# A change to a kernel

A Trainium2 kernel in raw Bass. Each change is traced through the code before it is run; then its result is given, and at the end why.

## The inputs

From the reference program:

~~~python
kernel_name = 'mk_macaron_d1_jaxref_r4_6b8d65'
~~~

The reference program's inputs, by name, type and shape:

~~~text
L0_attn_x: float32 [2, 2048, 256]
L0_attn_wq: float32 [16, 256, 16]
L0_attn_bq: float32 [16, 1, 16]
L0_attn_wk: float32 [16, 256, 16]
L0_attn_bk: float32 [16, 1, 16]
L0_attn_wv: float32 [16, 256, 16]
L0_attn_bv: float32 [16, 1, 16]
L0_attn_wo: float32 [256, 256]
L0_attn_bo: float32 [256]
L0_ffn_k0: bool [512, 1024]
L0_ffn_k1: bool [1024, 1024]
L0_ffn_k2: bool [1024, 256]
L0_ffn_s0: float32 []
L0_ffn_s1: float32 []
L0_ffn_s2: float32 []
~~~

## The kernel

This version passes the check below. Parts that the changes do not touch are left out, as marked.

~~~python
import math
from contextlib import ExitStack
from dataclasses import dataclass, replace
import concourse.bass as bass
from concourse import mybir
F32 = mybir.dt.float32
F16 = mybir.dt.float16
BF16 = mybir.dt.bfloat16
U8 = mybir.dt.uint8
U16 = mybir.dt.uint16
I32 = mybir.dt.int32
ACT = mybir.ActivationFunctionType
ALU = mybir.AluOpType
AX = mybir.AxisListType
P = 128
BANK = 512
EPS = 1e-5
@dataclass
class Step:
    kind: str
    u: int = 0
    m: int = 0
    on_act: bool = True
    lo: int = 0
    hi: int = 0
    n: int = 0
    bank: int = 0
    mm: int = 0
    act: int = 0
    dve: int = 0
# ... lines 31 to 37 stand in the diff
FILLS = {
    "turn_x": (4, (1, 1), (0, 2)),
    "l1": (4, (1, 1), (0, 2)),
    "l2": (16, (1, 1), (0, 2)),
    "l3": (32, (0, 1), (0, 1)),
    "qk": (2, (1, 1), (0, 2)),
    "gqk": (2, (1, 0), (1, 0)),
    "sq": (4, (0, 1), (0, 1)),
    "v": (4, (0, 2), (0, 2)),
    "out": (4, (0, 1), (0, 1)),
    "range": (1, (0, 5), (0, 5)),
}
class Numbers:
    def __init__(self):
        self.mm = self.act = self.dve = self.turn = 0
        self.held = [(0, 0)] * 8
    def lay(self, s, ring):
        n, helped, alone = FILLS[s.kind]
        s.lo, s.hi, s.n = 0, n, n
        s.bank = ring[self.turn % len(ring)]
        self.turn += 1
        s.free_act, s.free_dve = self.held[s.bank]
        add_act, add_dve = helped if s.on_act else alone
        self.mm, self.act, self.dve = self.mm + 1, self.act + add_act, self.dve + add_dve
        s.mm, s.act, s.dve, s.hi_dve = self.mm, self.act, self.dve, self.dve - 1
        self.held[s.bank] = (self.act if add_act else 0, self.dve if add_dve else 0)
def build(nc, x, wq, bq, wk, bk, wv, bv, wo_t, bo, k0, k1, k2, s0, s1, s2, out):
# ... lines 65 to 78 left out
    assert qblocks == 4 and kd == 2 and hd == 16 and heads == 16 and batches == 2
    ACT0_SCALE = 64.0
    ACT1_SCALE = 1.0 / 16.0
    SAFE_SCORE = 60.0
    score_scale = float(hd) ** -0.5
    SAFE_NORMS = 0.98 * SAFE_SCORE * 2.0 / score_scale
    QK_SCALE = 1024.0
    RING = 4
    PROBS = 16
    GROUP = 4
    STEP_BANKS = 2 * GROUP
    groups = batches * qblocks * heads // GROUP
# ... lines 91 to 96 stand in the diff
    def projections(u):
        return [Step("qk", u, n) for n in range(2 * kd)] + [Step("v", u, m) for m in range(2)]
    def norm_turn(kind, u):
        steps = [Step("norm", u, kind), Step("xn", u, kind)]
        if kind == 1 or u:
            steps += [Step("split", u, kind), Step("flip", u, kind)]
        return steps
    def turns(kind, u):
        return [Step(kind, u, k) for k in range(kd)]
    def from_attention(u):
        return ([Step("fetch", u, half) for half in range(kd)],
                [Step("heads", u, c) for c in range(kd * tpb)], [Step("out", u, m) for m in range(2)])
    def layers(u, ahead, behind):
        steps, divide, project = [], [], []
        after = behind is not None and behind < blocks
        if after:
            steps += norm_turn(1, behind)
        elif behind == blocks:
            steps.append(Step("peak"))
        if ahead is not None:
            if ahead >= blocks:
                fetch, divide, project = from_attention(ahead)
                steps += fetch
        early = after and behind % qblocks == qblocks - 1
        first = 4 if u < blocks else 2
        for m in range(kh):
            if m == 2 and ahead is not None and ahead < blocks:
                steps += norm_turn(0, ahead)
            if early and m == first:
                steps.append(Step("merge", behind))
            if early and m == first + 2:
                steps += projections(behind)
                if behind == qblocks - 1:
                    steps.append(Step("stage"))
            if early and m == first + 4:
                steps.append(Step("sq", behind))
            last = u == 2 * blocks - 2
            if project and m == (kh - 3 if last else kh - 2):
                steps += project + norm_turn(2, ahead)
            if last and m == 0:
                steps += divide[:tpb]
            steps.append(Step("l2", u, m))
            if last and m == 1:
                steps += divide[tpb:]
            if not last and m in (1, 3):
                steps += divide[2 * m - 2:2 * m + 2]
        if early and first + 4 == kh:
            steps.append(Step("sq", behind))
        if after and not early:
            steps.append(Step("merge", behind))
        steps += [Step("l3", u, m) for m in range(2)]
        if after and not early:
            steps += projections(behind)
        if behind == blocks:
            steps.append(Step("range", blocks - 1))
        if ahead is not None:
            steps += [Step("l1", ahead, m) for m in range(2)]
            if after and not early:
                steps.append(Step("sq", behind))
            steps += [Step("l1", ahead, m) for m in range(2, kh)]
        return steps + [Step("load", u + RING - 1)]
    side = norm_turn(0, 0) + [Step("w0", 0, 0)] + turns("turn_x", 0) + [Step("w0", 0, 1), Step("w0", 0, 2), Step("w1")]
    side += [Step("l1", 0, m) for m in range(kh)]
    for u in range(2 * blocks):
# ... lines 161 to 167 stand in the diff
    find = {}
    def lay(s, ring, on_act):
        s.on_act = on_act
        if s.kind in FILLS:
            numbers.lay(s, ring)
        find[s.kind, s.u, s.m] = s
# ... lines 174 to 184 stand in the diff
            elif s.kind in FILLS:
                columns.append(s)
            elif s.kind in LONG:
                waiting.append(s)
            else:
                lay(s, SHARED, False)
        while held and n > group_steps * (block_groups * (held[0].u - blocks) + 2 * (held[0].m + 1)):
            lay(held.pop(0), SHARED, False)
    def lay_long(most):
        def unfetched(s):
            return s.kind == "heads" and any((f.u, f.m) <= (s.u, s.m // tpb) for f in held)
# ... lines 196 to 202 stand in the diff
                bank.on_act = bank is t and t.kind in ("l1", "l2", "qk")
                numbers.lay(bank, SHARED)
# ... lines 205 to 273 stand in the diff
    lay_long(math.inf)
    if side[0].n:
        lay_pair(2 * side[0].n - side[0].hi)
# ... lines 277 to 284 stand in the diff
    for i in range(blocks):
        if i + 1 < RING:
            lay(Step("load", redo + i), WHOLE, True)
    for i in range(blocks):
        u = redo + i
        for s in norm_turn(1, u) + [Step("merge", u)] + [Step("gqk", u, n) for n in range(2 * kd)] + [
                Step("v", u, 0), Step("v", u, 1)]:
            lay(s, WHOLE, True)
        lay(Step("load", u + RING - 1), WHOLE, True)
    again_b = len(work)
    done_inputs = (numbers.mm, numbers.act, numbers.dve)
    redo_out = redo + blocks
    for i in range(blocks):
        u = redo_out + i
        fetch, divide, project = from_attention(u)
        for s in fetch + divide + project + norm_turn(2, u) + [Step("l1", u, m) for m in range(kh)] + [
                Step("l2", u, m) for m in range(kh)] + [Step("l3", u, t) for t in range(tpb // per_bank)]:
            lay(s, WHOLE, True)
        if u + RING - 1 < redo_out + blocks:
            lay(Step("load", u + RING - 1), WHOLE, True)
# ... lines 305 to 307 left out
    for s in work:
        if s.mate and s.last():
            changes_before[s.mm] = changes
            changes += 4 if s.kind == "l3" else 2
    norm_no, place, read_before, last_read = {}, {}, {}, find["l1", 0, kh - 1].mm
    for s in work:
        if s.kind == "norm":
            norm_no[s.u, s.m] = len(norm_no)
            place[s.u, s.m] = 0 if s.m == 1 or s.u == 0 else 1
            if place[s.u, s.m]:
                read_before[s.u], last_read = last_read, find["l1", s.u, kh - 1].mm
    flip_no = {(s.u, s.m): no for no, s in enumerate(s for s in work if s.kind == "flip")}
    merge_no = {u: no for no, u in enumerate(s.u for s in work if s.kind == "merge")}
    splits_before, squares_read, splits, last_qk = {}, {}, 0, None
    for s in work:
        if s.kind == "split":
            squares_read[s.u, s.m] = find["sq", last_qk, 0].mm if last_qk is not None else 0
            splits += 1
        elif s.kind == "qk" and s.last() and s.m >= 2:
            splits_before[s.u, s.m], last_qk = splits, s.u
    stores, last_norm = {}, {}
    for s in work:
        if s.kind == "l3":
# ... lines 331 to 333 left out
    def stores_until(u):
        return 32 * sum(stores.get(v, 0) for v in range(u % RING, u + 1, RING))
    with ExitStack() as ctx:
# ... lines 337 to 341 left out
        psum = ctx.enter_context(nc.psum_tensor("psum", [P, 8, BANK], F32))
# ... lines 343 to 359 left out
        prob = sb("prob", [P, PROBS, BANK], F32)
        q_st = sb("q_st", [P, 4, BANK], F16)
        k_st = sb("k_st", [P, 4, seq], F16)
# ... lines 363 to 387 left out
        raw_words = prob[:].rearrange("p s c -> p (s c)")
        n0, n1, n2 = 2 * kd * hidden // 4, kh * hidden // 4, kh * dim // 4
        assert n0 + n1 + n2 <= PROBS * BANK
# ... lines 391 to 416 left out
        mm_done, act_done, dve_done = sem("mm_done"), sem("act_done"), sem("dve_done")
        ln, ln_x, split, flipped, merged, squared, peaked, bo_added, halves = (
            sem(n) for n in ("ln", "ln_x", "split", "flipped", "merged", "squared", "peaked", "bo_added", "halves"))
        qk_sem, exp_sem, pv_sem = sem("qk"), sem("exp"), sem("pv")
        o_half, o_copied, den_inv, att_ready = sem("o_half"), sem("o_copied"), sem("den_inv"), sem("att_ready")
        g_zero, g_in, g_pe, g_max, g_mout, g_mrow, g_exp, g_pv, g_o = (
            sem(n) for n in ("g_zero", "g_in", "g_pe", "g_max", "g_mout", "g_mrow", "g_exp", "g_pv", "g_o"))
        g_out = [sem(f"g_out{n}") for n in range(2)]
        CONSTS = 6
        IDENT = 3
        FACTOR0, SCALARS = 4, 10
        WEIGHTS_IN = 16 * 10
# ... lines 429 to 435 stand in the diff
        out_factor = scal[:, 15:16]
        def pieces_out(m, n):
            return 16 * n * (2 - m % 2)
        def wait_hi(engine, s):
            if s.on_act:
                engine.wait_ge(act_done, s.act)
            else:
                engine.wait_ge(dve_done, s.hi_dve)
        def x_loads(u):
            return u // RING + 1 - (u % RING == 0)
        def load_x(u):
            i = block_of(u)
            ts = slice(i * tpb, (i + 1) * tpb)
# ... lines 449 to 457 left out
        def sp_loads():
            for t in range(0, tpb, 2):
                load_x0(sp, t)
            for n, s in enumerate((s0, s1, s2)):
# ... lines 462 to 477 left out
        def pool_constants():
# ... lines 479 to 481 left out
            pool.affine_select(out=ident[:], in_=ident[:], compare_op=ALU.not_equal, fill=1.0, base=0,
                               pattern=[[-1, P]], channel_multiplier=1).then_inc(consts, 1)
            ho = head_ones[:].rearrange("p (h e) -> p h e", e=hd // 4)
            pool.affine_select(out=ho, in_=ho, compare_op=ALU.is_ge, fill=0.0, base=0,
                               pattern=[[-hd, hpt], [0, hd // 4]], channel_multiplier=1).then_inc(consts, 1)
            pool.wait_ge(consts, 4)
            pool.affine_select(out=ho, in_=ho, compare_op=ALU.is_ge, fill=0.0, base=hd - 1,
# ... lines 489 to 495 left out
            for w in (wq_sb, wk_sb, bq_sb, bk_sb):
                pool.tensor_scalar(w[:], w[:], QK_SCALE, 0.0, ALU.mult, ALU.add).then_inc(qk_scaled, 1)
# ... lines 498 to 516 left out
        def dve_w0(m):
            cols = slice(*((0, hidden // 4), (hidden // 4, hidden // 2), (hidden // 2, hidden))[m])
# ... lines 519 to 526 left out
                dve.tensor_scalar(w1[:, k, :], k1_raw[:, k, :], scal[:, 13:14], scal[:, 14:15], ALU.mult, ALU.add
                                  ).then_inc(w1_dve, 1)
        def act_w1():
            act.wait_ge(scal_done, SCALARS)
            for k in range(0, kh, 2):
                act.wait_ge(k1_in[k // 2], 16)
                act.activation(w1[:, k, :], k1_raw[:, k, :], ACT.Identity, scale=scal[:, 13:14], bias=scal[:, 14:15]
                               ).then_inc(w1_act, 1)
        def pe_steps(steps):
            for s in steps:
# ... lines 537 to 547 stand in the diff
                    if s.m == 0:
                        pe_factors()
                        pe_turn_first()
                elif s.kind in FILLS and s.lo < s.hi:
                    pe_fill(s)
        def pe_warm_up(n):
            for _ in range(n):
                pe.matmul(psum[:, find["turn_x", 0, 0].bank, 0:P], ident[:], ident[:], start=True, stop=True)
        def pe_factors():
            pe.wait_ge(consts, IDENT)
# ... lines 558 to 568 left out
                pe.wait_ge(ln_x, t + 1)
                for k in range(kd):
                    mm = pe.transpose(psum[:, find["turn_x", 0, k].bank, t * P:(t + 1) * P], xn[:, 0, t, k * P:(k + 1) * P],
                                      ident[:])
                    if t == tpb - 1:
                        mm.then_inc(mm_done, 1)
        def pe_fill(s):
            u, m, bank = s.u, s.m, s.bank
            if s.lo == 0:
                if s.free_act:
# ... lines 579 to 586 stand in the diff
                    if u and m == 0 and j == 0:
                        pe.wait_ge(flipped, 16 * (flip_no[u, 0 if u < blocks else 2] + 1))
                    if u == 0 and m == 0 and half == 0:
                        wait_hi(pe, find["turn_x", u, k])
                        pe.wait_ge(w0_done, k + 1)
                    if u == 0 and m == kh // 2 and j < kd:
                        pe.wait_ge(w0_done, 2 * kd + k + 1)
                    if u == 0 and m == kh // 4 and half == 0:
                        pe.wait_ge(w0_done, kd + k + 1)
                    if u == 0 and m == 0 and half == 1:
                        pe.wait_ge(dve_done, find["turn_x", u, k].dve)
                    mm = pe.matmul(psum[:, bank, :], w0[:, k, m * P:(m + 1) * P], xt[:, half, k, :],
                                   start=(j == 0), stop=(j == s.n - 1))
                elif s.kind == "l2":
                    half, k = divmod(j, kh)
                    if m == 0 and half == 0:
                        wait_hi(pe, find["l1", u, k])
# ... lines 604 to 607 left out
                    if m == 0 and half == 1:
                        pe.wait_ge(dve_done, find["l1", u, k].dve)
                    mm = pe.matmul(psum[:, bank, :], w1[:, k, m * P:(m + 1) * P], (h0_hi, h0_lo)[half][:, k, :],
                                   start=(j == 0), stop=(j == s.n - 1))
                elif s.kind == "l3":
                    t, jj = divmod(j, 2 * kh)
                    half, k = divmod(jj, kh)
                    if m == 0 and t == 0 and half == 0:
                        wait_hi(pe, find["l2", u, k])
                        if u == 0:
                            pe.wait_ge(w2_done, 1)
                    if m == 0 and t == 0 and half == 1:
                        pe.wait_ge(dve_done, find["l2", u, k].dve)
# ... lines 621 to 623 left out
                elif s.kind in ("qk", "gqk"):
# ... lines 625 to 630 left out
                elif s.kind == "sq":
# ... lines 632 to 634 left out
                elif s.kind in ("v", "out"):
                    t, k = divmod(j, kd)
                    tile = m * per_bank + t
                    if s.kind == "out" and j == 0:
                        pe.wait_ge(att_ready, ready_after(u, m))
                    src, w = (at, wv_sb) if s.kind == "v" else (att_t, wo_sb)
                    mm = pe.matmul(psum[:, bank, t * dim:(t + 1) * dim], src[:, k, tile * P:(tile + 1) * P],
                                   w[:, k, :], start=(k == 0), stop=(k == kd - 1))
                elif s.kind == "range":
                    pe.wait_ge(peaked, 1)
                    mm = pe.transpose(psum[0:1, bank, 0:P], peak[:], ident[:])
            if s.last():
                mm.then_inc(mm_done, 1)
        def out_no(u):
# ... lines 649 to 655 stand in the diff
                for bank in (s, s.mate):
                    if bank.free_act:
                        pe.wait_ge(act_done, bank.free_act)
                    if bank.free_dve:
                        pe.wait_ge(dve_done, bank.free_dve)
            length = n // 2 if s.kind == "l3" else n
            for i in range(s.lo, s.hi):
                part, turned = (i // (2 * length), i // length % 2) if s.kind == "l3" else (0, i // length)
                j = i % length
                if turned and j == 0:
                    pe.wait_ge(halves, changes_before[s.mm] + 2 * (part + 1))
                term, k = divmod(j, length // 2) if s.kind in ("l1", "l2", "l3") else (0, j)
                column = part
                if s.kind in ("v", "out"):
                    column, k = divmod(j, kd)
                if not turned:
                    if s.kind == "l1" and s.m == 0 and i == 0:
                        pe.wait_ge(flipped, 16 * (flip_no[u, 0 if u < blocks else 2] + 1))
                    elif s.kind == "l2" and s.m == 0 or s.kind == "l3" and part == 0:
                        before = find["l1" if s.kind == "l2" else "l2", u, k]
                        if term == 0:
                            wait_hi(pe, before)
                        else:
                            pe.wait_ge(dve_done, before.dve)
                    elif s.kind == "qk" and s.m == 0 and i == 0:
# ... lines 681 to 684 left out
                for bank, first in ((s, 0), (s.mate, 1)):
                    r, m = (first + turned + part) % 2, bank.m
                    rows, cols = slice(64 * r, 64 * r + 64), slice(m * P, (m + 1) * P)
                    wide = slice(0, BANK)
                    if s.kind == "l1":
                        w, a = w0[rows, k, cols], xt[rows, term, k, :]
                    elif s.kind == "l2":
                        w, a = w1[rows, k, cols], (h0_hi, h0_lo)[term][rows, k, :]
                    elif s.kind == "qk":
                        w, a = (wq_sb, wk_sb)[m % 2][rows, k, m // 2 * P:(m // 2 + 1) * P], at[rows, k, :]
                    else:
                        tile = m * per_bank + column
# ... lines 697 to 740 stand in the diff
                                   v_sb[rows, b * key_tiles + t, GROUP * g4 + j, :], prob[rows, h % PROBS, :],
                                   start=(t == 0), stop=(t == key_tiles - 1))
            mm.then_inc(pv_sem, 1)
        def pe_attention(n):
            if n % group_steps == 0:
                g = n // group_steps
                pe.wait_ge(staged[g % 2], STAGE * (g // 2 + 1))
        def act_steps(steps):
# ... lines 749 to 755 stand in the diff
                    continue
                elif s.kind == "turn_x":
                    act.wait_ge(mm_done, s.mm)
                    act.wait_ge(scal_done, FACTOR0)
                    act.activation(xt[:, 0, m, :], psum[:, bank, :], ACT.Identity, scale=scal[:, 12:13]).then_inc(act_done, 1)
                elif s.kind in ("l1", "l2"):
                    hi = (h0_hi if s.kind == "l1" else h1_hi)[:, m, :]
                    act.wait_ge(mm_done, s.mm)
                    act.activation(hi, psum[:, bank, :], ACT.Relu).then_inc(act_done, 1)
                elif s.kind == "qk":
                    act.wait_ge(qk_scaled, 4)
                    act.wait_ge(mm_done, s.mm)
                    if u:
                        act.wait_ge(piece_out[m], pieces_out(m, u))
                    bias = (bq_sb, bk_sb)[m % 2][:, m // 2:m // 2 + 1]
                    act.activation(piece[:, m, 0, :], psum[:, bank, :], ACT.Identity, bias=bias).then_inc(act_done, 1)
                elif s.kind == "gqk":
                    act.wait_ge(mm_done, s.mm)
                    if u > redo:
                        act.wait_ge(piece_out[m], pieces_out(m, blocks) + 16 * (u - redo))
                    else:
# ... lines 777 to 793 stand in the diff
                if s.kind == "o":
                    dve_o(s.u)
                elif s.kind == "norm":
                    dve_norm(s)
                elif s.kind == "xn":
                    dve_xn(s)
                elif s.kind == "split":
                    dve_split(s)
                elif s.kind == "merge":
                    dve_merge(s)
# ... lines 804 to 811 left out
                elif s.kind not in FILLS or not s.last():
                    continue
                elif s.kind == "turn_x":
                    dve.wait_ge(act_done, s.act)
                    dve.scalar_tensor_tensor(xt[:, 1, m, :], psum[:, bank, :], scal[:, 12:13], xt[:, 0, m, :], ALU.mult,
                                             ALU.subtract).then_inc(dve_done, 1)
                elif s.kind in ("l1", "l2"):
                    hi, lo = (h0_hi, h0_lo) if s.kind == "l1" else (h1_hi, h1_lo)
                    if s.on_act:
                        dve.wait_ge(act_done, s.act)
                    else:
                        dve.wait_ge(mm_done, s.mm)
                        dve.tensor_scalar(hi[:, m, :], psum[:, bank, :], 0.0, None, ALU.max).then_inc(dve_done, 1)
                        dve.wait_ge(dve_done, s.hi_dve)
                    dve.scalar_tensor_tensor(lo[:, m, :], psum[:, bank, :], 0.0, hi[:, m, :], ALU.max, ALU.subtract
                                             ).then_inc(dve_done, 1)
                elif s.kind == "l3":
                    xs = x_sb[:, u % RING, m * per_bank:(m + 1) * per_bank, :].rearrange("p a b -> p (a b)")
                    dve.wait_ge(mm_done, s.mm)
                    dve.scalar_tensor_tensor(xs, psum[:, bank, :], out_factor, xs, ALU.mult, ALU.add).then_inc(dve_done, 1)
                elif s.kind == "qk":
                    bias = (bq_sb, bk_sb)[m % 2][:, m // 2:m // 2 + 1]
                    dve.wait_ge(qk_scaled, 4)
                    if s.on_act:
                        dve.wait_ge(act_done, s.act)
                    else:
                        dve.wait_ge(mm_done, s.mm)
                        dve.wait_ge(piece_out[m], pieces_out(m, u))
                        dve.tensor_scalar(piece[:, m, 0, :], psum[:, bank, :], bias, None, ALU.add).then_inc(dve_done, 1)
                        dve.wait_ge(dve_done, s.hi_dve)
                    dve.scalar_tensor_tensor(piece[:, m, 1, :], psum[:, bank, :], bias, piece[:, m, 0, :],
                                             ALU.add, ALU.subtract).then_inc(dve_done, 1)
                elif s.kind == "sq":
                    dve.wait_ge(mm_done, s.mm)
                    dve.reduce_max(norms[:, u:u + 1], psum[:, bank, :], AX.X).then_inc(dve_done, 1)
                elif s.kind == "v":
                    dve.wait_ge(mm_done, s.mm)
                    for t in range(per_bank):
                        dve.tensor_tensor(v_sb[:, block_of(u) * tpb + m * per_bank + t, :, 0:hd],
                                          psum[:, bank, t * dim:(t + 1) * dim].rearrange("p (h e) -> p h e", e=hd),
                                          bv_sb[:].rearrange("p (h e) -> p h e", e=hd), ALU.add).then_inc(dve_done, 1)
                elif s.kind == "out":
# ... lines 854 to 856 left out
                    dve.tensor_tensor(xs, psum[:, bank, :], xs, ALU.add).then_inc(dve_done, 1)
                elif s.kind == "range":
                    dve_range(s)
        def dve_norm(s):
            u, n = s.u, norm_no[s.u, s.m]
            m, base = moment[:, n % 2], LN_STEPS * n - (n > 0)
            if s.m == 2:
                dve.wait_ge(dve_done, find["out", u, 1].dve)
            elif s.m == 1 and u < blocks:
                dve.wait_ge(dve_done, find["l3", u, 1].dve)
# ... lines 867 to 882 left out
            for k in range(3):
# ... lines 884 to 893 left out
                to = rstd[:, n % 2, :] if k == 2 else root[:, 4, :] if k == 0 else root_i[:, 0, :].bitcast(F32)
                dve.scalar_tensor_tensor(to, factor, 1.5, y, ALU.add, ALU.mult).then_inc(ln, 1)
                y = to
# ... lines 897 to 908 left out
        def dve_split(s):
            no = flip_no[s.u, s.m]
            dve.wait_ge(ln_x, tpb * (norm_no[s.u, s.m] + 1))
            if no:
                dve.wait_ge(flipped, 16 * no)
# ... lines 914 to 918 left out
            else:
                rows = xn[:, 1].rearrange("p t (k d) -> p k t d", k=kd)
                dve.tensor_copy(xs[:, 0], rows).then_inc(split, 1)
                dve.wait_ge(split, 2 * no + 1)
                dve.tensor_tensor(xs[:, 1], rows, xs[:, 0], ALU.subtract).then_inc(split, 1)
        def dve_merge(s):
            no = merge_no[s.u]
            dve.wait_ge(flipped, 16 * (flip_no[s.u, 1] + 1))
            if no:
# ... lines 928 to 931 left out
        def dve_heads(s):
            half, c = divmod(s.m, tpb)
            no = out_no(s.u)
            cols = slice(c * P, (c + 1) * P)
            dve.wait_ge(att_in[half], 16 * 2 * (no + 1))
            dve.reciprocal(den_t[:, half, cols], den_t[:, half, cols]).then_inc(den_inv, 1)
            dve.wait_ge(den_inv, 2 * tpb * no + s.m + 1)
            dve.tensor_tensor(att_t[:, half, cols], att_t[:, half, cols], den_t[:, half, cols], ALU.mult
                              ).then_inc(att_ready, 1)
        def dve_o(g):
            dve.wait_ge(pv_sem, key_tiles * (g + 1))
            if g >= 2:
                dve.wait_ge(o_out[g % 2], O_MOVE * (g // 2))
            dve.tensor_copy(o_sb[:, g % 2, :], psum[:, O_BANKS[0], :]).then_inc(o_half, 1)
            dve.wait_ge(o_half, g + 1)
            dve.tensor_tensor(o_sb[:, g % 2, :], psum[:, O_BANKS[1], :], o_sb[:, g % 2, :], ALU.add).then_inc(o_copied, 1)
        def dve_peak():
            dve.wait_ge(dve_done, find["sq", blocks - 1, 0].dve)
            dve.reduce_max(peak[:], norms[:], AX.X).then_inc(peaked, 1)
        def dve_range(s):
# ... lines 952 to 954 left out
            dve.tensor_copy(row, psum[0:1, s.bank, 0:P]).then_inc(dve_done, 1)
            dve.wait_ge(dve_done, s.dve - 4)
            dve.tensor_tensor(both[:, :, 0, :], both[:, :, 0, :], both[:, :, 1, :], ALU.add).then_inc(dve_done, 1)
            dve.wait_ge(dve_done, s.dve - 3)
            dve.tensor_reduce(flag_f[0:1, 0:1], both[:, :, 0, :], AX.XY, ALU.max).then_inc(dve_done, 1)
            dve.wait_ge(dve_done, s.dve - 2)
            dve.tensor_scalar(flag_f[0:1, 1:2], flag_f[0:1, 0:1], SAFE_NORMS * QK_SCALE ** 2, None, ALU.is_le
                              ).then_inc(dve_done, 1)
            dve.wait_ge(dve_done, s.dve - 1)
            dve.tensor_scalar(flag[:], flag_f[0:1, 1:2], -1.0, 1.0, ALU.mult, ALU.add).then_inc(dve_done, 1)
        def squares(m):
            return square[:, m, :] if m < 2 else xs[:, 0].bitcast(BF16).rearrange("p k t d -> p k (t d)")[:, m - 2, :]
        def pool_steps(steps):
            for s in steps:
                u, m = s.u, s.m
                if s.kind == "qk" and s.last():
# ... lines 971 to 973 left out
                    elif u:
                        pool.wait_ge(mm_done, find["sq", u - 1, 0].mm)
# ... lines 976 to 981 left out
        def sp_steps(steps):
            for s in steps:
                u, m = s.u, s.m
                if s.kind == "att":
                    if s.u % group_steps == 0:
                        g = s.u // group_steps
                        if g + 1 < groups:
# ... lines 989 to 995 left out
                elif s.kind == "flip":
                    sp.wait_ge(split, 2 * (flip_no[u, m] + 1))
                    to, rows = (turned, xs[:].bitcast(U16)) if m == 1 else (xt, xs[:])
                    sp.dma_start(to.rearrange("p h k (t r) -> p (h k t) r", r=P), rows.rearrange("p h k t d -> p (h k t d)"),
# ... lines 1000 to 1002 left out
                elif s.kind not in FILLS or not s.last():
                    continue
                elif s.kind == "qk":
                    sp.wait_ge(dve_done, s.dve)
                    dims, columns = slice(m // 2 * P, (m // 2 + 1) * P), slice(u * BANK, (u + 1) * BANK)
                    if m % 2:
                        sp.dma_start(k_dram[dims, :, columns], piece[:, m]).then_inc(piece_out[m], 16)
                    else:
                        for half in range(2):
                            sp.dma_start(q_dram[dims, half, :, columns], piece[:, m]).then_inc(piece_out[m], 16)
                elif s.kind == "gqk":
                    i = block_of(u)
                    sp.wait_ge(act_done, s.act)
                    sp.dma_start(gqk_dram[m % 2, m // 2 * P:(m // 2 + 1) * P, i * BANK:(i + 1) * BANK], g_piece(m)
                                 ).then_inc(piece_out[m], 16)
                elif s.kind == "l3":
                    ts = slice(block_of(u) * tpb + m * per_bank, block_of(u) * tpb + (m + 1) * per_bank)
                    sp.wait_ge(dve_done, s.dve)
# ... lines 1021 to 1032 left out
        def sp_stage(g):
# ... lines 1034 to 1038 left out
            if g >= 2:
                sp.wait_ge(qk_sem, 2 * key_tiles * (g - 1))
            keys = slice(b * seq, (b + 1) * seq)
            queries = slice(qb * BANK, (qb + 1) * BANK)
            for pair in range(2):
                slot, h = g % 2 * 2 + pair, GROUP * g4 + 2 * pair
                dims = slice(h * hd, (h + 2) * hd)
                k_rows = k_dram[dims, :, keys].rearrange("d c t -> (d c) t")
                sp.dma_start(k_st[:, slot, :], k_rows.unsqueeze(1).broadcast_to((4 * hd, 2, seq))
                             ).then_inc(staged[g % 2], 16)
                sp.dma_start(q_st[:, slot, :], q_dram[dims, :, :, queries].rearrange("d k c t -> (d k c) t")
                             ).then_inc(staged[g % 2], 16)
        def sp_o(g):
            qb, g4 = divmod(g, block_groups)
            cols = slice(qb * BANK, (qb + 1) * BANK)
            sp.wait_ge(o_copied, O_ZEROED + g + 1)
            for j in range(GROUP):
                h = GROUP * g4 + j
# ... lines 1057 to 1059 left out
        def sp_fetch(u, half):
            i, no = block_of(u), out_no(u)
# ... lines 1062 to 1068 left out
            if no:
                before = find["out", u - 1 if u != redo_out else redo - 1, 1]
                sp.wait_ge(mm_done, before.mm)
            cols = slice(i * BANK, (i + 1) * BANK)
# ... lines 1073 to 1076 left out
        g_words = prob[:].rearrange("p s c -> p (s c)")
        gp = prob[:, 0:4]
# ... lines 1079 to 1087 left out
        def g_piece(m):
            return prob[:, m, :]
        def sp_maxima():
            for n, (b, h) in enumerate(all_heads):
                keys, hrows = slice(b * seq, (b + 1) * seq), slice(h * hd, (h + 1) * hd)
# ... lines 1093 to 1104 left out
                for qb in range(qblocks):
                    cols = slice(b * seq + qb * BANK, b * seq + (qb + 1) * BANK)
# ... lines 1107 to 1109 left out
        def pe_maxima():
            for n, (b, h) in enumerate(all_heads):
# ... lines 1112 to 1144 left out
        def act_maxima():
            for n in range(len(all_heads)):
                for qb in range(qblocks):
                    for t in range(key_tiles):
# ... lines 1149 to 1152 left out
                        act.activation(gp[:, e % 4, :], psum[:, t % 2, :], ACT.Exp,
                                       scale=score_scale / QK_SCALE ** 2).then_inc(g_exp, 1)
# ... lines 1155 to 1165 left out
                    dve.wait_ge(g_pe, G_PE * n + s + 1)
                    dve.tensor_reduce(gmax[:, s:s + 1], psum[:, 4 * (s % 2):4 * (s % 2) + 4, :], AX.XY, ALU.max,
                                      negate=True).then_inc(g_max, 1)
                dve.wait_ge(g_pe, G_PE * n + key_tiles + 1)
                dve.tensor_copy(gmrow, psum[0:key_tiles, 0, 0:P]).then_inc(g_max, 1)
                for qb in range(qblocks):
                    o = n * qblocks + qb
                    dve.wait_ge(g_pv, (o + 1) * key_tiles)
                    if o >= 2:
                        dve.wait_ge(g_out[qb % 2], 16 * 2 * (o // 2))
                    dve.tensor_copy(go[0:va, qb % 2, :], psum[0:va, 4 + qb % 2, :]).then_inc(g_o, 1)
# ... lines 1177 to 1183 stand in the diff
        pool_constants()
        fast = work[:tail_at]
        pe_steps(fast)
        act_steps(fast)
        dve_steps(fast)
        pool_steps(fast)
        sp_steps(fast)
        in_range = find["range", blocks - 1, 0]
        for engine in (pe, act, dve, pool, sp):
            engine.wait_ge(dve_done, in_range.dve)
        out_of_range = nc.values_load(flag[0:1, 0:1], min_val=0, max_val=1)
        tail = work[tail_at:again_a]
# ... lines 1196 to 1202 left out
        with nc.If(out_of_range > 0):
            for engine in (pe, act, dve, pool, sp):
                engine.wait_ge(mm_done, done_fast[0])
                engine.wait_ge(act_done, done_fast[1])
                engine.wait_ge(dve_done, done_fast[2])
                for i in range(RING):
                    engine.wait_ge(x_out[i], stores_until(2 * blocks - RING + (i - 2 * blocks) % RING))
            inputs = work[again_a:again_b]
# ... lines 1211 to 1214 left out
            pe.wait_ge(act_done, done_inputs[1])
            pe.wait_ge(dve_done, done_inputs[2])
# ... lines 1217 to 1220 left out
            outputs = work[again_b:]
# ... lines 1222 to 1227 left out
            for i in range(RING):
                last = redo_out + blocks - RING + (i - redo_out - blocks) % RING
                sp.wait_ge(x_out[i], stores_until(last))
# ... lines 1231 to 1255 left out
~~~

## The check

Each version is built for the chip and then run in the instruction-level simulator with its race detector on. The run must end, and the outputs must be finite and agree with the reference within bounds. A version can fail by a data race, a semaphore race, a deadlock, NaN or inf, wrong values, a read of memory that it has not written, or a refusal by the build. The simulator fills memory that was never written with NaN and refuses most reads of bytes that still belong to an earlier tile. The race detector takes semaphore waits and drains, with what follows from them, as order. Queue order serves between TensorE's matmuls and transposes, except in the row-tile case below; on another engine it does not order a compute instruction's write after an earlier compute instruction's read, whatever the distance. It also counts as data races, when nothing orders them, two engines on one PSUM bank and 32-partition quadrant, reads included; two matmuls from different row tiles of one tiling mode into one bank and quadrant; and two Pool instructions in which different Q7 cores both read or both write the same 16 partitions, the cores being counted from each operand's start partition. A wait on an engine's compute instruction covers its earlier compute instructions. Most reads of SBUF or PSUM bytes last written under another tensor's name are refused, padding included.

## Change 1, to the kernel above

~~~diff
--- before.py
+++ after.py
@@ -31,7 +31,8 @@
     hi_dve: int = 0
     free_act: int = 0
     free_dve: int = 0
-    free_exp: int = 0
+    free_o: int = 0
+    narrow: bool = False
     mate: object = None
     def last(self):
         return self.hi == self.n
@@ -91,6 +92,7 @@
     group_steps = key_tiles // 2
     att_steps = groups * group_steps
     block_groups = heads // GROUP
+    O_ZEROED = 1
     SCORES = [0, 1, 2, 3]
     O_BANKS = [4, 5]
     SHARED = [6, 7]
@@ -161,7 +163,7 @@
         side += layers(u, u + 1 if u + 1 < 2 * blocks else None, u - 1 if 0 < u <= blocks + 1 else None)
     side = [s for s in side if s.kind != "load" or s.u < 2 * blocks]
     ahead_of_attention = [s.kind in FILLS for s in side[:[(s.kind, s.u) for s in side].index(("l2", qblocks + 1))]]
-    in_turn = SCORES + SHARED
+    in_turn = SCORES + SHARED + O_BANKS[1:]
     WHOLE = [in_turn[(i - sum(ahead_of_attention)) % len(in_turn)] for i in range(len(in_turn))]
     numbers = Numbers()
     work = []
@@ -174,11 +176,12 @@
         work.append(s)
     while not (side[0].kind == "l2" and side[0].u == qblocks + 1):
         lay(side.pop(0), WHOLE, True)
-    PAIRS = {"l1": (2, 2, 4), "l2": (2, 2, 4), "l3": (4, 4, 8), "qk": (0, 1, 1), "v": (1, 1, 2), "out": (1, 1, 2)}
+    GAP = {"l1": 4, "l2": 4, "l3": 8, "qk": 1, "v": 2, "out": 2}
+    o_left = numbers.held[O_BANKS[1]]
     LONG = {"norm": 1.0, "xn": 0.3, "split": 0.4, "flip": 1.0, "merge": 0.4, "heads": 0.26, "peak": 0.3}
     waiting, held, columns = [], [], []
     def lay_idle(n):
-        while side and side[0].kind not in PAIRS:
+        while side and side[0].kind not in GAP:
             s = side.pop(0)
             if s.kind == "fetch":
                 held.append(s)
@@ -196,7 +199,7 @@
         while waiting and LONG[waiting[0].kind] <= most and not unfetched(waiting[0]):
             most -= LONG[waiting[0].kind]
             lay(waiting.pop(0), SHARED, False)
-    def lay_pair(slots):
+    def lay_pair(slots, narrow=False):
         s, t = side[0], side[1]
         if not s.n:
             for bank in (s, t):
@@ -205,69 +208,76 @@
                 find[bank.kind, bank.u, bank.m] = bank
             s.hi = 0
         lo, s.hi = s.hi, s.hi + slots
-        work.append(replace(s, lo=lo, hi=s.hi, n=2 * s.n, mate=t))
+        work.append(replace(s, lo=lo, hi=s.hi, n=2 * s.n, mate=t, narrow=narrow))
         if s.hi == 2 * s.n:
             s.lo, s.hi = 0, s.n
             work.append(replace(t, lo=t.n, hi=t.n))
             del side[0:2]
-    taken = []
-    score_bank, bank_left, exp_groups, exp_done = [], [], [], []
-    def lay_scores(n):
-        for h in range(STEP_BANKS * n, STEP_BANKS * (n + 1)):
-            if len(taken) < len(SCORES):
-                bank_left.append(("fill", numbers.held[SCORES[len(taken)]]))
-            else:
-                bank_left.append(taken[-len(SCORES)])
-            score_bank.append(SCORES[len(taken) % len(SCORES)])
-            taken.append(("exp", h))
-    def lay_exps(n, groups):
-        for first, count in groups:
-            h = STEP_BANKS * n + first
-            if count == 2 and score_bank[h + 1] != score_bank[h] + 1:
-                exp_groups.append((h, 1))
-                exp_groups.append((h + 1, 1))
-                exp_done.extend((len(exp_groups) - 1, len(exp_groups)))
-            else:
-                exp_groups.append((h, count))
-                exp_done.extend(count * (len(exp_groups),))
-    def score_skip():
-        taken.append(taken[-len(SCORES)])
-    def lay_column(s):
-        kind, h = taken[-len(SCORES)]
-        assert kind == "exp"
-        s.free_exp = exp_done[h]
-        lay(s, SCORES[len(taken) % len(SCORES):][:1], False)
-        taken.append(("dve", s.dve - 4 if s.kind == "range" else s.dve))
-        score_skip()
-    for n in range(att_steps):
-        work.append(Step("att", n))
-        lay_scores(n)
-        work.append(Step("score", n, 0))
+    scores_left = [numbers.held[bank] for bank in SCORES]
+    def lay_score(no, narrow=False):
+        n, pair = divmod(no, STEP_BANKS // 2)
+        if pair == 0:
+            work.append(Step("att", n))
+        work.append(Step("score", n, pair, narrow=narrow))
+    def lay_values(tile):
+        work.append(Step("values", tile // 2, tile % 2))
+    def lay_turn(n):
         lay_idle(n)
         if side[0].kind != "l2":
             lay_long(math.inf)
-        elif n >= 4 and side[0].hi + sum(PAIRS["l2"]) < 2 * FILLS["l2"][0]:
+        else:
             lay_long(1.0)
-        for between, slots in enumerate(((2, 2, 4), (2, 2, 2), (1, 2, 2), (1, 2, 2))[n] if n < 4 else PAIRS[side[0].kind]):
-            if slots:
-                lay_pair(slots)
-            if between == 1 and n:
-                work.append(Step("values", n - 1, 0))
-            work.append(Step("score", n, 1 + between))
-        if n == 0:
-            lay_pair(8)
+    def lay_column():
         if columns and not side[0].n:
-            lay_exps(n, ((0, 2), (2, 2), (4, 1), (5, 1), (6, 2)))
-            lay_column(columns.pop(0))
+            lay(columns.pop(0), SHARED, False)
+    lay_score(0)
+    lay_score(1)
+    lay_turn(0)
+    lay_pair(5)
+    lay_score(2)
+    lay_pair(5)
+    lay_score(3)
+    lay_pair(6)
+    for n in range(1, att_steps, 2):
+        no, tile, whole = 4 * n, 2 * (n - 1), n + 1 < att_steps
+        lay_turn(n)
+        if side[0].kind == "l1" and whole:
+            for _ in range(2):
+                lay_pair(4)
+                lay_score(no)
+                no += 1
+            for _ in range(2):
+                lay_values(tile)
+                lay_score(no, True)
+                no, tile = no + 1, tile + 1
+            lay_turn(n)
+            for _ in range(2):
+                lay_pair(4, True)
+                lay_score(no, True)
+                no += 1
+            for _ in range(2):
+                lay_values(tile)
+                lay_score(no, True)
+                no, tile = no + 1, tile + 1
         else:
-            lay_exps(n, ((0, 2), (2, 2), (4, 2), (6, 2)))
-        if n:
-            work.append(Step("values", n - 1, 1))
-            if n % group_steps == 0:
-                work.append(Step("o", n // group_steps - 1))
-        if n == group_steps * (groups // 2 - 1):
+            gap = GAP[side[0].kind]
+            for _ in range(4):
+                lay_pair(gap)
+                lay_score(no)
+                no += 1
+            if side[0].kind == "l2" and side[0].n:
+                lay_long(1.0)
+            for between in range(4):
+                lay_values(tile)
+                if between == 2:
+                    lay_column()
+                if whole:
+                    lay_score(no, True)
+                no, tile = no + 1, tile + 1
+        if (n + 1) % group_steps == 0 and whole:
+            work.append(Step("o", n // group_steps))
+        if n == group_steps * (groups // 2) - 7:
             assert ("v", blocks - 1, 1) in find
-    work += [Step("values", att_steps - 1, tile) for tile in range(2)]
     work.append(Step("o", groups - 1))
     while held:
         lay(held.pop(0), SHARED, False)
@@ -277,8 +287,14 @@
     assert not columns
     work.append(Step("att_end"))
     tail_at = len(work)
+    TAIL = SCORES + SHARED + O_BANKS[1:]
+    numbers.turn = 0
+    numbers.held[O_BANKS[1]] = (0, 0)
     while side:
-        lay(side.pop(0), WHOLE, True)
+        s = side.pop(0)
+        lay(s, TAIL, True)
+        if s.kind in FILLS and s.bank == O_BANKS[1] and s.free_act == s.free_dve == 0:
+            s.free_o = O_ZEROED + groups
     done_fast = (numbers.mm, numbers.act, numbers.dve)
     again_a, again_b = len(work), 0
     redo = 2 * blocks
@@ -429,7 +445,6 @@
         LN_STEPS = 2 * tpb + 13
         STAGE = 16 * 2 * 2
         O_MOVE = 16 * 2 * GROUP
-        O_ZEROED = 1
         x_tiles = x.rearrange("b s d -> (b s) d").rearrange("(t p) d -> p t d", p=P)
         x1_tiles = x1_dram.rearrange("(t p) d -> p t d", p=P)
         out_tiles = out.rearrange("b s d -> (b s) d").rearrange("(t p) d -> p t d", p=P)
@@ -537,11 +552,11 @@
                 if s.kind == "att":
                     pe_attention(s.u)
                 elif s.kind == "score":
-                    pe_scores(s.u, s.m)
+                    pe_scores(s.u, s.m, s.narrow)
                 elif s.kind == "values":
                     pe_values(s.u, s.m)
                 elif s.kind == "att_end":
-                    pe.wait_ge(exp_sem, len(exp_groups))
+                    pe.wait_ge(exp_sem, exp_no(STEP_BANKS * att_steps - 1))
                 elif s.mate:
                     pe_pair(s)
                 elif s.kind == "turn_x":
@@ -579,8 +594,8 @@
                     pe.wait_ge(act_done, s.free_act)
                 if s.free_dve:
                     pe.wait_ge(dve_done, s.free_dve)
-                if s.free_exp:
-                    pe.wait_ge(exp_sem, s.free_exp)
+                if s.free_o:
+                    pe.wait_ge(o_copied, s.free_o)
             for j in range(s.lo, s.hi):
                 if s.kind == "l1":
                     half, k = divmod(j, kd)
@@ -649,7 +664,9 @@
             return u - blocks if u < redo else u - redo_out + blocks
         def ready_after(u, m):
             return 2 * tpb * out_no(u) + tpb + per_bank * (m + 1)
-        QUARTERS = [slice(c, c + P // 4) for c in range(0, P, P // 4)]
+        def columns_of(narrow):
+            width = P // 4 if narrow else P
+            return [slice(c, c + width) for c in range(0, P, width)]
         def pe_pair(s):
             u, n = s.u, s.mate.n
             if s.lo == 0:
@@ -697,44 +714,44 @@
                         src, wide_w = {"l3": ((h1_hi, h1_lo)[term], w2), "v": (at, wv_sb), "out": (att_t, wo_sb)}[s.kind]
                         wide = slice(column * dim, (column + 1) * dim)
                         w, a = src[rows, k, tile * P:(tile + 1) * P], wide_w[rows, k, :]
-                    for c in QUARTERS:
+                    for c in columns_of(s.narrow):
                         mm = pe.matmul(psum[c, bank.bank, wide], w[:, c], a,
                                        start=(turned == 0 and j == 0), stop=(turned == 1 and j == length - 1))
                     if i == 2 * n - 1:
                         mm.then_inc(mm_done, 1)
                     elif not turned and j == length - 1:
                         mm.then_inc(halves, 1)
-        def pe_scores(n, pair):
+        def pe_scores(n, pair, narrow):
             g, tp = divmod(n, group_steps)
             t = 2 * tp + pair // 2
             slot = g % 2 * 2 + pair % 2
             h = STEP_BANKS * n + 2 * pair
-            for r in range(2):
-                kind, left = bank_left[h + r]
-                if kind == "exp":
-                    pe.wait_ge(exp_sem, exp_done[left])
-                elif kind == "dve":
-                    pe.wait_ge(dve_done, left)
-                else:
-                    pe.wait_ge(act_done, left[0])
-                    pe.wait_ge(dve_done, left[1])
+            if h < len(SCORES):
+                for act_left, dve_left in scores_left[h:h + 2]:
+                    pe.wait_ge(act_done, act_left)
+                    pe.wait_ge(dve_done, dve_left)
+            else:
+                pe.wait_ge(exp_sem, exp_no(h + 1 - len(SCORES)))
             for r in range(2):
                 rows = slice(64 * r, 64 * r + 64)
-                for c in QUARTERS:
-                    mm = pe.matmul(psum[c, score_bank[h + r], :], k_st[rows, slot, t * P:(t + 1) * P][:, c],
+                for c in columns_of(narrow):
+                    mm = pe.matmul(psum[c, SCORES[(h + r) % len(SCORES)], :], k_st[rows, slot, t * P:(t + 1) * P][:, c],
                                    q_st[rows, slot, :], start=True, stop=True)
             mm.then_inc(qk_sem, 1)
         def pe_values(n, tile):
             g, tp = divmod(n, group_steps)
             b, g4 = g // (qblocks * block_groups), g % block_groups
             t = 2 * tp + tile
+            if n == 0 and tile == 0:
+                pe.wait_ge(act_done, o_left[0])
+                pe.wait_ge(dve_done, o_left[1])
             if t == 0:
                 pe.wait_ge(o_copied, O_ZEROED + g)
                 pe.wait_ge(dve_done, find["v", (b + 1) * qblocks - 1, 1].dve)
             for j in range(GROUP):
                 h = STEP_BANKS * n + GROUP * tile + j
                 if j % 2 == 0:
-                    pe.wait_ge(exp_sem, exp_done[h + 1])
+                    pe.wait_ge(exp_sem, exp_no(h))
                 for r in range(2):
                     rows = slice(64 * r, 64 * r + 64)
                     mm = pe.matmul(psum[32 * j:32 * j + va, O_BANKS[r], :],
@@ -749,7 +766,7 @@
             for s in steps:
                 u, m, bank = s.u, s.m, s.bank
                 if s.kind == "score":
-                    act_exps(s.u, 2 * s.m, 2 * s.m + 2)
+                    act_exps(STEP_BANKS * s.u + 2 * s.m)
                 elif s.kind == "w1":
                     act_w1()
                 elif not s.on_act or s.kind not in FILLS or not s.last():
@@ -777,17 +794,15 @@
                         act.wait_ge(piece_out[m], pieces_out(m, blocks))
                     bias = (bq_sb, bk_sb)[m % 2][:, m // 2:m // 2 + 1]
                     act.activation(g_piece(m), psum[:, bank, :], ACT.Identity, bias=bias).then_inc(act_done, 1)
-        def act_exps(n, lo, hi):
-            for h, count in exp_groups[exp_done[STEP_BANKS * n] - 1:exp_done[STEP_BANKS * (n + 1) - 1]]:
-                last = h + count - 1
-                if not lo <= last - STEP_BANKS * n < hi:
-                    continue
-                act.wait_ge(qk_sem, last // 2 + 1)
-                if last >= PROBS:
-                    act.wait_ge(pv_sem, (last - PROBS) // GROUP + 1)
-                bank, to = score_bank[h], h % PROBS
-                act.activation(prob[:, to:to + count, :], psum[:, bank:bank + count, :], ACT.Exp,
-                               scale=score_scale / QK_SCALE ** 2).then_inc(exp_sem, 1)
+        def exp_no(h):
+            return h // 2 + 1
+        def act_exps(h):
+            act.wait_ge(qk_sem, h // 2 + 1)
+            if h >= PROBS:
+                act.wait_ge(pv_sem, (h - PROBS) // GROUP + 1)
+            bank, to = SCORES[h % len(SCORES)], h % PROBS
+            act.activation(prob[:, to:to + 2, :], psum[:, bank:bank + 2, :], ACT.Exp,
+                           scale=score_scale / QK_SCALE ** 2).then_inc(exp_sem, 1)
         def dve_steps(steps):
             for s in steps:
                 u, m, bank = s.u, s.m, s.bank
@@ -1177,7 +1192,7 @@
         sp_loads()
         act_loads()
         dve.memset(table[:], 1.0).then_inc(table_seed, 1)
-        dve.memset(psum[:, O_BANKS[0]:O_BANKS[1] + 1, :], 0.0).then_inc(o_copied, 1)
+        dve.memset(psum[:, O_BANKS[0], :], 0.0).then_inc(o_copied, 1)
         act.wait_ge(table_seed, 1)
         act.activation(table[0:1, 0:1], table[0:1, 1:2], ACT.Exp).then_inc(table_ready, 1)
         act_factors()
~~~

### Trace

1. The diff, hunk by hunk.
   - `Step`: `free_exp` goes; `free_o` and `narrow` come. `O_ZEROED` moves up.
   - `in_turn` gains bank 5, so `WHOLE` has seven banks.
   - `PAIRS` becomes `GAP`, and `o_left` records bank 5's last readers.
   - `lay_pair` takes `narrow`. `lay_scores`, `lay_exps` and the score-bank ring for columns go. `lay_column` now puts sq/range fills on `SHARED` (banks 6, 7).
   - The attention loop runs two steps per trip, with an `l1` branch and an else branch.
   - `TAIL` ring, with `free_o` on bank 5's first use.
   - `pe_fill` waits on `o_copied` for `free_o`; the matmul column split is 32 or 128 wide.
   - `pe_scores` and `pe_values` use the fixed `exp_no(h) = h // 2 + 1`, and `act_exps` issues one exp per score pair in that numbering.
   - The DVE memset covers bank 4 only.

2. Sizes. `l2` has 16 fills and `kh` is 8; key_tiles is 16, group_steps 8, groups 32 and att_steps 256. An `l2` pair has 32 slots, `l3` 64, `l1` 8, `qk` 4, and `v` and `out` 8.

3. Are probabilities and score banks ordered? Score `no` has h = 2·no and waits for `exp_no(2no - 3)` = no-1, so exp no-2 is complete. That exp was the last reader of the same two banks. Score 4 (h = 8) waits for 3 and score 511 waits for 510. Scores 0 and 1 wait for `scores_left`. For `prob`, exp `no` needs values tile (no-8)//2. In a plain trip, scores 4n..4n+3 need at most tile 2n-3, laid in the previous trip; score 4n+4 comes after tile 2n-2, which its exp needs. `if h >= PROBS: act.wait_ge(pv_sem, ...)` closes this without a cycle.

4. Values. Tile k waits for `exp_no(h)` of scores 2k and 2k+1. In trip n the first tile is 2n-2, and scores up to at least 4n+1 are laid. In trip n=7 the tiles are 12..15, so `o` of group 0 follows its sixteenth values step. Trip 255 lays four scores (1020..1023) and tiles 508..511, and `o` 31 is laid after the loop. Counts match.

5. Bank 5 is no longer zeroed. Does `dve_o` read unwritten rows there? Before attention, `WHOLE` puts full 128-partition fills on bank 5, so its padding rows are finite. The first value matmul there waits for `o_left` through `pe.wait_ge(dve_done, o_left[1])`. Bank 4 is in neither `WHOLE` nor `TAIL`, and it is memset. In the tail, the first bank-5 fill has its held pair at (0, 0) and waits for `o_copied` at 1+32, which `dve_o(31)` gives. This closes.

6. Do pairs divide evenly into trips? `l2` takes 16 slots per trip, so two trips; step 0 plus trip n=1 give 5+5+6+16 = 32. `l3` takes 2 trips, each `qk` pair 1, `v` 1, `out` 1, and `l1` two pairs per trip. Block u=5 then takes 14 further trips, u=6 15, u=7 and u=8 16 each, u=9 13, and u=10..13 13 each: 126 in all. The last two of 128 trips do one `l2` pair of u=14, so trip 255 is never on `l1`. The `v` of block 7 is laid about n=103, before the assert at n=121.

7. Where do column fills go now? `lay_column` is called only in the else branch, at `between == 2`, and lays only `if columns and not side[0].n`. The `l1` branch has no such call. Question: can `sq` slip behind something that depends on it?

8. Follow `sq` of block 4. `layers(5, 6, 4)` has behind=4 and is not early, so its end is l3, projections(4), l1(6,0..1), `sq` 4, l1(6,2..7).
   - Trip A (`l1`): two `lay_pair(4)` finish l1 0 and 1. The second `lay_turn` pops `sq` into `columns`, and l1 2 and 3 follow. Nothing lays the column.
   - Trip B (`l1`): l1 4..7. Again nothing lays it.
   - Trip C: `lay_idle` moves norm, xn, split and flip of (5, kind 1) into `waiting`, and side[0] is l2 of u=6. `lay_long(1.0)` lays norm (1.0). Four `lay_pair(4)` reach 16 of 32. Then `if side[0].kind == "l2" and side[0].n: lay_long(1.0)` lays xn (0.3) and split (0.4), and 0.3 remains, too little for flip. At `between == 2`, side[0].n is 16, so no column is laid.
   - Trip D: flip, then the pair reaches 32 and is finished. At `between == 2`, side[0].n is 0, and `sq` 4 is laid on `SHARED`.
   The order in `work` is therefore split(5,1), end of the l2(6,0)/(6,1) pair, `sq` 4.

9. What does split wait for? `elif s.kind == "qk" and s.last() and s.m >= 2: ... last_qk = s.u` gives last_qk = 4 before split(5,1). So `squares_read[5, 1] = find["sq", 4, 0].mm`. If the l2 pair has mm numbers k+1 and k+2, `sq` 4 has k+3. `squares(m)` places two of the squares in `xs[:, 0]`, the buffer split overwrites, and `squares_read` names that dependence. The wait on `mm_done` in `dve_split` would be in left-out lines 914 to 918; the table exists only for it. Vector work is then held until the `sq` matmul has completed.

10. What does `sq` wait for on TensorE? `numbers.lay` sets `s.free_act, s.free_dve = self.held[s.bank]`. The pair occupied both banks 6 and 7, so whichever bank `sq` gets, held carries the dve count of l2(6,0) or l2(6,1). `pe_fill` runs `pe.wait_ge(dve_done, s.free_dve)`. Those increments come from the `l1`/`l2` branch of `dve_steps`, at the position of the finished pair, behind split(5,1) in the Vector stream. The wait for split blocks that stream.

11. The cycle: DVE split(5,1) waits for mm_done of `sq` 4; PE `sq` 4 waits for dve_done of the l2(6) pair; DVE issues that readout only after split. The deleted text kept this open in two ways: the old column ran in the same step as its `l1` pair, and it used a score bank guarded by `free_exp`. Neither remains. The ring parity does not matter, since both shared banks belong to the pair.

12. Other places. The narrow split changes how many weight columns, and so how many output partitions, one matmul takes; outputs at `psum[0:128]` are legal. A column never falls inside a pair, by `not side[0].n`, and mates still get different banks. Fetches: u=14, half 1 needs n > 224, and u=13 starts at n=227.

13. Forecast: the run should stop early in attention, around block 5's split, with Vector and TensorE waiting on each other. This holds on every schedule, since both are in-order streams. The only reserve is the left-out wait in `dve_split`; without it the same order would be a race on `xs`.

Verdict before the run: it deadlocks (chance of passing: 8 in 100).

### Result

The version deadlocked.

~~~text
DeadlockException: Deadlock detected!
simulate(): machine quiescent with 11 timeline(s) still parked — deadlock:
  Core 0: PE waits for DVE, DVE waits for PE.
  The program has branches, so an instruction said to be still to come may never run.
  Core 0: PE is stuck at I-4011 (EventSemaphore, just before kernel.py:649): dve_done (Sem143) is 172 and must be >= 174. DVE I-23857 (TensorScalarPtr, kernel.py:839) would add 1, but comes 2 instructions after I-23854, where DVE is stuck; 483 more instructions would add to it.
  Core 0: DVE is stuck at I-23854 (TensorCopy, kernel.py:933): mm_done (Sem141) is 154 and must be >= 155. PE I-4021 (Matmult, kernel.py:649) would add 1, but comes 7 instructions after I-4011, where PE is stuck; 416 more instructions would add to it.
  Core 0: ACT is stuck at I-20027 (EventSemaphore, just before kernel.py:804): qk (Sem153) is 130 and must be >= 131. PE I-4030 (Matmult, kernel.py:738) would add 1, but comes 15 instructions after I-4011, where PE is stuck; 893 more instructions would add to it.
  Core 0
~~~

## Trying a fix

Steps 7 to 11 found it. PE's dve_done 174 is the l2 pair's readout, behind DVE's TensorCopy of split; mm_done 155 is sq. ACT merely lacks the next score. The l1 branch must call lay_column after its second pair, before the next split is laid.

~~~diff
--- before.py
+++ after.py
@@ -258,4 +258,5 @@
             for _ in range(2):
                 lay_values(tile)
+                lay_column()
                 lay_score(no, True)
                 no, tile = no + 1, tile + 1
~~~

Blocks 4, 5 and 6 get `sq` right after l1 pair 2 and 3, ahead of the next split; block 7's lands with the `out` pair, also ahead of its split. `range` uses the same call. Each call is outside a pair, so the mm and dve numbers keep stream order; the banks of later pairs swap consistently. The remaining risk is a fault hidden later, in bank 5's tail or redo use. Chance of passing: 77 in 100.

The patched version passed the check.

The run confirms that `sq` laid in the `l1` branch ends the deadlock and that no other fault shows; it was not run on a chip. This cures the order and keeps the change's trips and banks. "Must" is too strong: for this cycle, any place ahead of the next split and not inside a half-laid pair would do. "Each call is outside a pair" holds for the added calls. The call in the other branch is also reached halfway through `l2` and `l3` pairs, where `not side[0].n` keeps it from laying anything.

## Why change 1 failed

The rule: each engine takes its instructions in the order of `work`, so a fill must not wait for a readout that stands behind an instruction waiting for that same fill. `squares_read[s.u, s.m] = find["sq", last_qk, 0].mm` ties a split to the `sq` of the last block whose `qk` was laid before it, and `numbers.lay` ties `sq` to the last readout of its bank.

Before the change, `lay_column` was also called in `l1` steps and put `sq` on a score bank. A chip would hang as well: the semaphore waits are circular, and Vector is strict FIFO while TensorE reorders only weight loads.

The trace in hindsight. Steps 8 to 11 decided it, and the cause is the one reported.

Step 6 is false in "Block u=5 then takes 14 further trips". After step 0 and trip n=1 there are 13 (6 for `l2`, 2 `l3`, 2 `qk`, 1 `v`, 2 `l1`). 14 includes n=1, and so does the total of 126.

Step 9 rested on left-out lines 914 to 918. The message confirms the wait: line 933 less the shift of 15 is 918, inside them. Step 10 left open which mate's bank `sq` gets; 172 + 2 = 174 fits l2(6,0). The alternative race in step 13 falls away. The patched version passed, so no second fault stood behind this one in the check.

To carry over. When a static scheduler defers a fill past later work or moves it to another bank ring, write out the per-engine order. Check that the bank's previous readout does not sit behind an instruction that waits for that same fill.
